# A change to a kernel

A Trainium2 kernel in Tile for eight cores. Each change is traced through the code before it is run; then its result is given, and at the end why.

## The inputs

From the reference program:

~~~python
kernel_name = 'mk_adaln_ffn_d1_seqx_r4_b4e9ee'
~~~

The reference program's inputs, by name, type and shape, before any split over the cores:

~~~text
x: bfloat16 [32, 64, 512]
cond_1024: bfloat16 [32, 256]
L0_cond_W3: bfloat16 [256, 512]
L0_cond_b3: bfloat16 [512]
L0_cond_W2: bfloat16 [512, 512]
L0_cond_b2: bfloat16 [512]
L0_ffn_W_fc: bfloat16 [2048, 512]
L0_ffn_W_proj: bfloat16 [512, 2048]
~~~

## The kernel

This version passes the check below.

~~~python
import concourse.bass as bass
import concourse.tile as tile
from concourse import mybir
from concourse.libnrt import PhysicalAddress, get_dma_mask_from_physical, logical_to_physical_core_id
from concourse.masks import make_identity
BF = mybir.dt.bfloat16
F32 = mybir.dt.float32
U16 = mybir.dt.uint16
ALU = mybir.AluOpType
ACT = mybir.ActivationFunctionType
ALL = ("core_a", "core_b", "hbm")
GROUPS = [list(range(8))]
POOL = mybir.EngineType.Pool
PIECES = [(0, 0, 512), (1, 0, 512)]
def chip_of(arm):
    me = arm.logical % 8
    phys = [logical_to_physical_core_id(arm.logical - me + r, arm.node_id_4, trn_type="TRN2") for r in range(8)]
    return me, [PhysicalAddress.from_phys(p) for p in phys]
def lowest(mask, n):
    got = 0
    while n:
        low = mask & -mask
        got, mask, n = got | low, mask ^ low, n - 1
    return got
def spread(me, cores):
    taken, masks = 0, {}
    for r in sorted(range(8), key=lambda r: get_dma_mask_from_physical(cores[me].phys, cores[r].phys).bit_count()):
        m = lowest(get_dma_mask_from_physical(cores[me].phys, cores[r].phys) & ~taken, 2)
        masks[r], taken = m, taken | m
    return masks
def input_shard_spec():
    return {
        "x": (ALL, None, None),
        "cond_1024": (ALL, None),
        "L0_ffn_W_fc": (ALL, None),
        "L0_ffn_W_proj": (None, ALL),
    }
def kernel(tc, ins, outs):
    nc = tc.nc
    out = outs[0]
    x, cond = ins["x"], ins["cond_1024"]
    W3, b3, W2, b2 = (ins["L0_cond_" + k] for k in ("W3", "b3", "W2", "b2"))
    wfc, wpj = ins["L0_ffn_W_fc"], ins["L0_ffn_W_proj"]
    with (
        tc.sbuf_pool(name="sb", bufs=1) as sb,
        tc.psum_pool(name="ps", bufs=5) as ps,
        tc.psum_pool(name="pso", bufs=1) as pso,
    ):
        wf = [sb.tile([128, 512], BF, name=f"wf{j}") for j in range(2)]
        wp = sb.tile([128, 4, 256], BF, name="wp")
        rows = sb.tile([16, 128], BF, name="rows")
        xt = sb.tile([128, 2, 512], BF, name="xt")
        W3t = sb.tile([128, 2, 512], BF, name="W3t")
        W2t = sb.tile([128, 4, 512], BF, name="W2t")
        for j in range(2):
            nc.sync.dma_start(out=wf[j][:], in_=wfc[j * 128:(j + 1) * 128, :])
        nc.scalar.dma_start(out=wp[:], in_=wpj.rearrange("(i p) h -> p i h", p=128))
        nc.gpsimd.dma_start(out=rows[0:8, :], in_=cond.rearrange("b (k p) -> (b k) p", p=128))
        nc.gpsimd.dma_start(out=rows[8:12, :], in_=b3.rearrange("(k p) -> k p", p=128))
        nc.gpsimd.dma_start(out=rows[12:16, :], in_=b2.rearrange("(k p) -> k p", p=128))
        nc.sync.dma_start(out=xt[:], in_=x.rearrange("b s d -> (b s) d").rearrange("(t p) d -> p t d", p=128))
        nc.scalar.dma_start(out=W3t[:], in_=W3.rearrange("(k p) d -> p k d", p=128))
        nc.sync.dma_start(out=W2t[:], in_=W2.rearrange("(k p) d -> p k d", p=128))
        nc.scalar.preload_act_table(ACT.Sqrt)
        ident = sb.tile([128, 128], BF, name="ident")
        make_identity(nc, ident[:])
        mix = sb.tile([128, 128], BF, name="mix")
        nc.vector.tensor_scalar(mix[:], ident[:], 64.0, None, op0=ALU.mult)
        for a in range(2):
            blk = mix[a * 64:(a + 1) * 64, a * 64:(a + 1) * 64]
            nc.vector.tensor_scalar(blk, blk, 1.0, None, op0=ALU.add)
        ones = sb.tile([128, 1], BF, name="ones")
        nc.vector.memset(ones[:], 1.0)
        def quantize(w, n, tag):
            g = n // 64
            ssum = sb.tile([128, g], F32, name="ssum" + tag)
            sc = sb.tile([128, g], BF, name="sc" + tag)
            hs = sb.tile([128, g], BF, name="hs" + tag)
            m = sb.tile([128, n], BF, name="m" + tag)
            ss = sb.tile([128, n], BF, name="ss" + tag)
            q = sb.tile([128, n], BF, name="q" + tag)
            a = sb.tile([128, n], BF, name="a" + tag)
            ag = a[:].rearrange("p (g e) -> p g e", e=64)
            nc.vector.tensor_scalar(a[:].bitcast(U16), w.bitcast(U16), 0x7FFF, None, op0=ALU.bitwise_and)
            nc.vector.tensor_reduce(ssum[:], ag, axis=mybir.AxisListType.X, op=ALU.add)
            nc.vector.tensor_scalar(sc[:], ssum[:], 1.0 / 64, 1e-8, op0=ALU.mult, op1=ALU.max)
            nc.vector.tensor_scalar(hs[:], sc[:], 0.5, None, op0=ALU.mult)
            scb = sc[:].bitcast(U16).unsqueeze(2).to_broadcast([128, g, 64])
            hsb = hs[:].unsqueeze(2).to_broadcast([128, g, 64])
            nc.vector.tensor_tensor(m[:].rearrange("p (g e) -> p g e", e=64), ag, hsb, op=ALU.is_gt)
            nc.vector.scalar_tensor_tensor(
                out=ss[:].bitcast(U16).rearrange("p (g e) -> p g e", e=64),
                in0=w.bitcast(U16).rearrange("p (g e) -> p g e", e=64), scalar=0x8000, in1=scb,
                op0=ALU.bitwise_and, op1=ALU.bitwise_or)
            nc.vector.tensor_tensor(q[:], m[:], ss[:], op=ALU.mult)
            return q
        mine = [sb.tile([128, n], BF, name=f"mine{c}") for c, n in enumerate((512, 512, 1024))]
        every = [sb.tile([128, 8, n], BF, name=f"every{c}") for c, n in enumerate((512, 512, 1024))]
        for j in range(2):
            q = quantize(wf[j][:], 512, f"f{j}")
            pt = ps.tile([128, 512], BF, name="pt", tag="work")
            for dk in range(4):
                nc.tensor.transpose(pt[:, dk * 128:(dk + 1) * 128], q[:, dk * 128:(dk + 1) * 128], ident[:])
            nc.scalar.copy(mine[j][:], pt[:])
        q = quantize(wp[:].rearrange("p i h -> p (i h)"), 1024, "p")
        for hk in range(2):
            pt = ps.tile([128, 512], BF, name="pt", tag="work")
            for i in range(4):
                nc.tensor.transpose(pt[:, i * 128:(i + 1) * 128],
                                    q[:, i * 256 + hk * 128:i * 256 + hk * 128 + 128], ident[:])
            nc.scalar.copy(mine[2][:, hk * 512:(hk + 1) * 512], pt[:])
        prow = ps.tile([128, 16], BF, name="prow", tag="work")
        nc.tensor.transpose(prow[:], rows[:], ident[0:16, 0:16])
        colT = sb.tile([128, 8], BF, name="colT")
        bias = sb.tile([128, 8], F32, name="bias")
        nc.vector.tensor_copy(colT[:], prow[:, 0:8])
        nc.vector.tensor_copy(bias[:], prow[:, 8:16])
        pq = ps.tile([128, 4, 4], F32, name="pq", tag="work")
        cq = colT[:].rearrange("p (b k) -> p k b", k=2)
        for dc in range(4):
            for k in range(2):
                nc.tensor.matmul(pq[:, dc, :], lhsT=W3t[:, k, dc * 128:(dc + 1) * 128], rhs=cq[:, k, :],
                                 start=(k == 0), stop=(k == 1))
        qe = sb.tile([128, 4, 4], F32, name="qe")
        for dc in range(4):
            nc.scalar.activation(qe[:, dc, :], pq[:, dc, :], ACT.Relu, bias=bias[:, dc:dc + 1])
        xx = sb.tile([128, 4, 256], BF, name="xx")
        for dc in range(4):
            px = ps.tile([128, 256], F32, name="px", tag="work")
            for t in range(2):
                nc.tensor.matmul(px[:, t * 128:(t + 1) * 128], lhsT=xt[:, t, dc * 128:(dc + 1) * 128],
                                 rhs=mix[:], start=True, stop=True)
            nc.vector.tensor_tensor(
                xx[:, dc, :].rearrange("p (b s) -> p b s", s=64),
                px[:].rearrange("p (b s) -> p b s", s=64),
                qe[:, dc, :].unsqueeze(2).to_broadcast([128, 4, 64]), op=ALU.mult)
        y = sb.tile([128, 4, 256], BF, name="y")
        for ec in range(4):
            py = ps.tile([128, 256], F32, name="py", tag="work")
            for dc in range(4):
                nc.tensor.matmul(py[:], lhsT=W2t[:, dc, ec * 128:(ec + 1) * 128], rhs=xx[:, dc, :],
                                 start=(dc == 0), stop=(dc == 3))
            nc.scalar.activation(y[:, ec, :], py[:], ACT.Relu, bias=bias[:, 4 + ec:5 + ec])
        with tc.collective(replica_groups=GROUPS, shared_outs=[e[:] for e in every], sems=3) as cc:
            for arm in tc.SwitchCoreId([POOL]):
                me, cores = chip_of(arm)
                masks = spread(me, cores)
                for c in range(3):
                    cc.remote_dma_fused([
                        bass.RemoteDMATransfer(
                            dma_engine_mask=masks[r], src=mine[c][:],
                            dst=bass.Dst(every[c][:, me, :], rid=cores[r].rid, pnc=cores[r].pnc,
                                         write_sem=cc.sems[c].sem))
                        for r in range(8)])
            for c in range(3):
                cc.wait_inc(cc.sems[c], 16, acquire=[every[c][:]])
        pss = pso.tile([128, 2], F32, name="pss")
        h2 = sb.tile([128, 16, 256], BF, name="h2")
        sq = sb.tile([128, 16, 256], BF, name="sq")
        for j in range(2):
            for s in range(8):
                c = j * 8 + s
                ph = ps.tile([128, 256], F32, name="ph", tag="work")
                for dk in range(4):
                    nc.tensor.matmul(ph[:], lhsT=every[j][:, s, dk * 128:(dk + 1) * 128], rhs=y[:, dk, :],
                                     start=(dk == 0), stop=(dk == 3))
                r = sb.tile([128, 256], BF, name="r", tag="r", bufs=3)
                nc.scalar.activation(r[:], ph[:], ACT.Relu)
                nc.vector.tensor_tensor(h2[:, c, :], r[:], r[:], op=ALU.mult)
                nc.gpsimd.tensor_tensor(sq[:, c, :], h2[:, c, :], h2[:, c, :], op=ALU.mult)
        rs = sb.tile([128, 2], F32, name="rs")
        ot = [sb.tile([128, c1 - c0], BF, name=f"ot{i}") for i, (t, c0, c1) in enumerate(PIECES)]
        fin = [sb.tile([128, 8, c1 - c0], BF, name=f"fin{i}") for i, (t, c0, c1) in enumerate(PIECES)]
        for t in range(2):
            for c in range(16):
                nc.tensor.matmul(pss[:, t:t + 1], lhsT=sq[:, c, t * 128:(t + 1) * 128], rhs=ones[:],
                                 start=(c == 0), stop=(c == 15))
            nc.vector.tensor_scalar(rs[:, t:t + 1], pss[:, t:t + 1], 1.0 / 2048, 1.1920928955078125e-07,
                                    op0=ALU.mult, op1=ALU.add)
            nc.scalar.activation(rs[:, t:t + 1], rs[:, t:t + 1], ACT.Sqrt)
            nc.vector.reciprocal(rs[:, t:t + 1], rs[:, t:t + 1])
        for i, (t, c0, c1) in enumerate(PIECES):
            po = pso.tile([128, c1 - c0], F32, name=f"po{i}")
            for c in range(16):
                nc.tensor.matmul(po[:], lhsT=h2[:, c, t * 128:(t + 1) * 128],
                                 rhs=every[2][:, c % 8, (c // 8) * 512 + c0:(c // 8) * 512 + c1],
                                 start=(c == 0), stop=(c == 15))
            nc.vector.scalar_tensor_tensor(out=ot[i][:], in0=po[:], scalar=rs[:, t:t + 1],
                                           in1=xt[:, t, c0:c1], op0=ALU.mult, op1=ALU.add)
        with tc.collective(replica_groups=GROUPS, shared_outs=[f[:] for f in fin], sems=len(PIECES)) as cc:
            for arm in tc.SwitchCoreId([POOL]):
                me, cores = chip_of(arm)
                if not me:
                    cc.wait_entry_barrier(synchronizes=[f[:] for f in fin])
                for i in range(len(PIECES)):
                    if me:
                        cc.remote_dma(fin[i][:, me, :], ot[i][:], remote_sem=cc.sems[i], pid=cores[0].pnc,
                                      routing_id=cores[0].rid,
                                      dma_engine_mask=lowest(get_dma_mask_from_physical(cores[me].phys, cores[0].phys), 8))
                    else:
                        cc.wait_inc(cc.sems[i], 7 * 8, acquire=[fin[i][:]])
        ov = out.rearrange("b s d -> (b s) d").rearrange("(r t p) d -> p r t d", r=8, p=128)
        first = nc.sync.partition_id() == 0
        for i, (t, c0, c1) in enumerate(PIECES):
            nc.sync.dma_start(out=ov[:, 0, t, c0:c1], in_=ot[i][:])
            nc.sync.dma_start(out=ov[:, 1:, t, c0:c1], in_=fin[i][:, 1:, :], cond=first,
                              bounds_check="skip_entire_dma")
~~~

## The check

Each version is built for the chip and then run in the instruction-level simulator with its race detector on. The run must end, and the outputs must be finite and agree with the reference within bounds. A version can fail by a data race, a semaphore race, a deadlock, NaN or inf, wrong values, a read of memory that it has not written, or a refusal by the build. The simulator fills memory that was never written with NaN and refuses most reads of bytes that still belong to an earlier tile. Tile gives a tile its slot at its first write; tiles of one tag take their slots in the order in which the code first writes them, while other ready work may be reordered; a deadlock over slots is found when the kernel is built.

## Change 1, to the kernel above

~~~diff
--- before.py
+++ after.py
@@ -11,7 +11,7 @@
 ALL = ("core_a", "core_b", "hbm")
 GROUPS = [list(range(8))]
 POOL = mybir.EngineType.Pool
-PIECES = [(0, 0, 512), (1, 0, 512)]
+PIECES = [(0, 0, 512), (1, 0, 256), (1, 256, 512)]
 def chip_of(arm):
     me = arm.logical % 8
     phys = [logical_to_physical_core_id(arm.logical - me + r, arm.node_id_4, trn_type="TRN2") for r in range(8)]
@@ -22,12 +22,6 @@
         low = mask & -mask
         got, mask, n = got | low, mask ^ low, n - 1
     return got
-def spread(me, cores):
-    taken, masks = 0, {}
-    for r in sorted(range(8), key=lambda r: get_dma_mask_from_physical(cores[me].phys, cores[r].phys).bit_count()):
-        m = lowest(get_dma_mask_from_physical(cores[me].phys, cores[r].phys) & ~taken, 2)
-        masks[r], taken = m, taken | m
-    return masks
 def input_shard_spec():
     return {
         "x": (ALL, None, None),
@@ -52,63 +46,57 @@
         xt = sb.tile([128, 2, 512], BF, name="xt")
         W3t = sb.tile([128, 2, 512], BF, name="W3t")
         W2t = sb.tile([128, 4, 512], BF, name="W2t")
+        ident = sb.tile([128, 128], BF, name="ident")
+        make_identity(nc, ident[:])
         for j in range(2):
             nc.sync.dma_start(out=wf[j][:], in_=wfc[j * 128:(j + 1) * 128, :])
-        nc.scalar.dma_start(out=wp[:], in_=wpj.rearrange("(i p) h -> p i h", p=128))
-        nc.gpsimd.dma_start(out=rows[0:8, :], in_=cond.rearrange("b (k p) -> (b k) p", p=128))
-        nc.gpsimd.dma_start(out=rows[8:12, :], in_=b3.rearrange("(k p) -> k p", p=128))
-        nc.gpsimd.dma_start(out=rows[12:16, :], in_=b2.rearrange("(k p) -> k p", p=128))
+        nc.sync.dma_start(out=wp[:], in_=wpj.rearrange("(i p) h -> p i h", p=128))
         nc.sync.dma_start(out=xt[:], in_=x.rearrange("b s d -> (b s) d").rearrange("(t p) d -> p t d", p=128))
-        nc.scalar.dma_start(out=W3t[:], in_=W3.rearrange("(k p) d -> p k d", p=128))
+        nc.sync.dma_start(out=W3t[:], in_=W3.rearrange("(k p) d -> p k d", p=128))
+        nc.sync.dma_start(out=rows[0:8, :], in_=cond.rearrange("b (k p) -> (b k) p", p=128))
+        nc.sync.dma_start(out=rows[8:12, :], in_=b3.rearrange("(k p) -> k p", p=128))
+        nc.sync.dma_start(out=rows[12:16, :], in_=b2.rearrange("(k p) -> k p", p=128))
         nc.sync.dma_start(out=W2t[:], in_=W2.rearrange("(k p) d -> p k d", p=128))
+        first = nc.sync.partition_id() == 0
         nc.scalar.preload_act_table(ACT.Sqrt)
-        ident = sb.tile([128, 128], BF, name="ident")
-        make_identity(nc, ident[:])
+        gmean = sb.tile([128, 128], BF, name="gmean")
+        nc.vector.memset(gmean[:], 0.0)
+        for a in range(2):
+            nc.vector.memset(gmean[a * 64:(a + 1) * 64, a * 64:(a + 1) * 64], 1.0 / 128)
+        ones = sb.tile([128, 1], BF, name="ones")
+        nc.vector.memset(ones[:], 1.0)
+        def quantize(blocks, dst):
+            pt = ps.tile([128, 512], BF, name="pt", tag="work")
+            for i, blk in enumerate(blocks):
+                nc.tensor.transpose(pt[:, i * 128:(i + 1) * 128], blk, ident[:])
+            a2 = sb.tile([128, 512], BF, name="a2", tag="a2", bufs=3)
+            sg = sb.tile([128, 512], BF, name="sg", tag="sg", bufs=3)
+            sc = sb.tile([128, 512], BF, name="sc", tag="sc", bufs=3)
+            m = sb.tile([128, 512], BF, name="m", tag="m", bufs=3)
+            nc.scalar.activation(a2[:], pt[:], ACT.Abs, scale=2.0)
+            pm = ps.tile([128, 512], F32, name="pm", tag="work")
+            nc.tensor.matmul(pm[:], lhsT=gmean[:], rhs=a2[:], start=True, stop=True)
+            nc.scalar.activation(sg[:], pt[:], ACT.Sign)
+            nc.vector.tensor_scalar(sc[:], pm[:], 1e-8, None, op0=ALU.max)
+            nc.vector.tensor_tensor(m[:], a2[:], sc[:], op=ALU.is_gt)
+            nc.vector.tensor_tensor(m[:], m[:], sg[:], op=ALU.mult)
+            nc.vector.tensor_tensor(dst, m[:], sc[:], op=ALU.mult)
+        mine = [sb.tile([128, 1024], BF, name=f"mine{c}") for c in range(2)]
+        every = [sb.tile([128, 8, 1024], BF, name=f"every{c}") for c in range(2)]
+        for j in range(2):
+            quantize([wf[j][:, k * 128:(k + 1) * 128] for k in range(4)], mine[0][:, j * 512:(j + 1) * 512])
+        for hk in range(2):
+            quantize([wp[:, i, hk * 128:(hk + 1) * 128] for i in range(4)], mine[1][:, hk * 512:(hk + 1) * 512])
+        with tc.collective(replica_groups=GROUPS, shared_outs=[e[:] for e in every], sems=2) as cc:
+            for c in range(2):
+                inc = cc.remote_dma_broadcast_einops(every[c][:], mine[c][:], remote_sem=cc.sems[c],
+                                                     repeat="R p f -> S p R f")
+                cc.wait_inc(cc.sems[c], inc, acquire=[every[c][:]])
         mix = sb.tile([128, 128], BF, name="mix")
         nc.vector.tensor_scalar(mix[:], ident[:], 64.0, None, op0=ALU.mult)
         for a in range(2):
             blk = mix[a * 64:(a + 1) * 64, a * 64:(a + 1) * 64]
             nc.vector.tensor_scalar(blk, blk, 1.0, None, op0=ALU.add)
-        ones = sb.tile([128, 1], BF, name="ones")
-        nc.vector.memset(ones[:], 1.0)
-        def quantize(w, n, tag):
-            g = n // 64
-            ssum = sb.tile([128, g], F32, name="ssum" + tag)
-            sc = sb.tile([128, g], BF, name="sc" + tag)
-            hs = sb.tile([128, g], BF, name="hs" + tag)
-            m = sb.tile([128, n], BF, name="m" + tag)
-            ss = sb.tile([128, n], BF, name="ss" + tag)
-            q = sb.tile([128, n], BF, name="q" + tag)
-            a = sb.tile([128, n], BF, name="a" + tag)
-            ag = a[:].rearrange("p (g e) -> p g e", e=64)
-            nc.vector.tensor_scalar(a[:].bitcast(U16), w.bitcast(U16), 0x7FFF, None, op0=ALU.bitwise_and)
-            nc.vector.tensor_reduce(ssum[:], ag, axis=mybir.AxisListType.X, op=ALU.add)
-            nc.vector.tensor_scalar(sc[:], ssum[:], 1.0 / 64, 1e-8, op0=ALU.mult, op1=ALU.max)
-            nc.vector.tensor_scalar(hs[:], sc[:], 0.5, None, op0=ALU.mult)
-            scb = sc[:].bitcast(U16).unsqueeze(2).to_broadcast([128, g, 64])
-            hsb = hs[:].unsqueeze(2).to_broadcast([128, g, 64])
-            nc.vector.tensor_tensor(m[:].rearrange("p (g e) -> p g e", e=64), ag, hsb, op=ALU.is_gt)
-            nc.vector.scalar_tensor_tensor(
-                out=ss[:].bitcast(U16).rearrange("p (g e) -> p g e", e=64),
-                in0=w.bitcast(U16).rearrange("p (g e) -> p g e", e=64), scalar=0x8000, in1=scb,
-                op0=ALU.bitwise_and, op1=ALU.bitwise_or)
-            nc.vector.tensor_tensor(q[:], m[:], ss[:], op=ALU.mult)
-            return q
-        mine = [sb.tile([128, n], BF, name=f"mine{c}") for c, n in enumerate((512, 512, 1024))]
-        every = [sb.tile([128, 8, n], BF, name=f"every{c}") for c, n in enumerate((512, 512, 1024))]
-        for j in range(2):
-            q = quantize(wf[j][:], 512, f"f{j}")
-            pt = ps.tile([128, 512], BF, name="pt", tag="work")
-            for dk in range(4):
-                nc.tensor.transpose(pt[:, dk * 128:(dk + 1) * 128], q[:, dk * 128:(dk + 1) * 128], ident[:])
-            nc.scalar.copy(mine[j][:], pt[:])
-        q = quantize(wp[:].rearrange("p i h -> p (i h)"), 1024, "p")
-        for hk in range(2):
-            pt = ps.tile([128, 512], BF, name="pt", tag="work")
-            for i in range(4):
-                nc.tensor.transpose(pt[:, i * 128:(i + 1) * 128],
-                                    q[:, i * 256 + hk * 128:i * 256 + hk * 128 + 128], ident[:])
-            nc.scalar.copy(mine[2][:, hk * 512:(hk + 1) * 512], pt[:])
         prow = ps.tile([128, 16], BF, name="prow", tag="work")
         nc.tensor.transpose(prow[:], rows[:], ident[0:16, 0:16])
         colT = sb.tile([128, 8], BF, name="colT")
@@ -141,19 +129,6 @@
                 nc.tensor.matmul(py[:], lhsT=W2t[:, dc, ec * 128:(ec + 1) * 128], rhs=xx[:, dc, :],
                                  start=(dc == 0), stop=(dc == 3))
             nc.scalar.activation(y[:, ec, :], py[:], ACT.Relu, bias=bias[:, 4 + ec:5 + ec])
-        with tc.collective(replica_groups=GROUPS, shared_outs=[e[:] for e in every], sems=3) as cc:
-            for arm in tc.SwitchCoreId([POOL]):
-                me, cores = chip_of(arm)
-                masks = spread(me, cores)
-                for c in range(3):
-                    cc.remote_dma_fused([
-                        bass.RemoteDMATransfer(
-                            dma_engine_mask=masks[r], src=mine[c][:],
-                            dst=bass.Dst(every[c][:, me, :], rid=cores[r].rid, pnc=cores[r].pnc,
-                                         write_sem=cc.sems[c].sem))
-                        for r in range(8)])
-            for c in range(3):
-                cc.wait_inc(cc.sems[c], 16, acquire=[every[c][:]])
         pss = pso.tile([128, 2], F32, name="pss")
         h2 = sb.tile([128, 16, 256], BF, name="h2")
         sq = sb.tile([128, 16, 256], BF, name="sq")
@@ -162,12 +137,12 @@
                 c = j * 8 + s
                 ph = ps.tile([128, 256], F32, name="ph", tag="work")
                 for dk in range(4):
-                    nc.tensor.matmul(ph[:], lhsT=every[j][:, s, dk * 128:(dk + 1) * 128], rhs=y[:, dk, :],
+                    nc.tensor.matmul(ph[:], lhsT=every[0][:, s, j * 512 + dk * 128:j * 512 + (dk + 1) * 128], rhs=y[:, dk, :],
                                      start=(dk == 0), stop=(dk == 3))
                 r = sb.tile([128, 256], BF, name="r", tag="r", bufs=3)
                 nc.scalar.activation(r[:], ph[:], ACT.Relu)
                 nc.vector.tensor_tensor(h2[:, c, :], r[:], r[:], op=ALU.mult)
-                nc.gpsimd.tensor_tensor(sq[:, c, :], h2[:, c, :], h2[:, c, :], op=ALU.mult)
+                nc.vector.tensor_tensor(sq[:, c, :], h2[:, c, :], h2[:, c, :], op=ALU.mult)
         rs = sb.tile([128, 2], F32, name="rs")
         ot = [sb.tile([128, c1 - c0], BF, name=f"ot{i}") for i, (t, c0, c1) in enumerate(PIECES)]
         fin = [sb.tile([128, 8, c1 - c0], BF, name=f"fin{i}") for i, (t, c0, c1) in enumerate(PIECES)]
@@ -183,7 +158,7 @@
             po = pso.tile([128, c1 - c0], F32, name=f"po{i}")
             for c in range(16):
                 nc.tensor.matmul(po[:], lhsT=h2[:, c, t * 128:(t + 1) * 128],
-                                 rhs=every[2][:, c % 8, (c // 8) * 512 + c0:(c // 8) * 512 + c1],
+                                 rhs=every[1][:, c % 8, (c // 8) * 512 + c0:(c // 8) * 512 + c1],
                                  start=(c == 0), stop=(c == 15))
             nc.vector.scalar_tensor_tensor(out=ot[i][:], in0=po[:], scalar=rs[:, t:t + 1],
                                            in1=xt[:, t, c0:c1], op0=ALU.mult, op1=ALU.add)
@@ -200,7 +175,6 @@
                     else:
                         cc.wait_inc(cc.sems[i], 7 * 8, acquire=[fin[i][:]])
         ov = out.rearrange("b s d -> (b s) d").rearrange("(r t p) d -> p r t d", r=8, p=128)
-        first = nc.sync.partition_id() == 0
         for i, (t, c0, c1) in enumerate(PIECES):
             nc.sync.dma_start(out=ov[:, 0, t, c0:c1], in_=ot[i][:])
             nc.sync.dma_start(out=ov[:, 1:, t, c0:c1], in_=fin[i][:, 1:, :], cond=first,
~~~

### Trace

1. The diff, hunk by hunk.
 - `PIECES` goes from two entries to three. It sets the count and widths of `ot`, `fin` and `po`, the semaphore count of the second collective, and the output stores.
 - `spread` is removed.
 - `ident` moves up. The loads of `wp`, `W3t` and `rows` move to `nc.sync`, and `first` moves up.
 - New `gmean`, with `ones` moved. `quantize(blocks, dst)` is rewritten: tags `a2`, `sg`, `sc`, `m` with `bufs=3`, and PSUM tiles `pt` and `pm` in tag `work`.
 - `mine` and `every` become two tiles each of 1024 columns per core. The first collective moves ahead of `mix` and uses `remote_dma_broadcast_einops` with two semaphores.
 - The old collective is removed.
 - The reads of `every[j]` become `every[0]` with a `j * 512` offset, and `every[2]` becomes `every[1]`. `sq` moves from `nc.gpsimd` to `nc.vector`.
 - The pools `ps` (`bufs=5`) and `pso` (`bufs=1`) are not in the diff and so stay as they were.

2. PSUM, since `PIECES` drives a PSUM name: how many banks do the pools hold? `ps` has one tag in use: `pt`, `pm`, `prow`, `pq`, `px`, `py` and `ph` all write `tag="work"`. The largest is `pm`, [128, 512] F32, which is 2048 bytes, one bank. Five slots make five banks.
 `pso` holds `pss = pso.tile([128, 2], F32, name="pss")`, one slot padded to a bank, and `po = pso.tile([128, c1 - c0], F32, name=f"po{i}")`. With the old list, i is 0 and 1: two names of 2048 bytes each, two banks. That total is 5 + 1 + 2 = 8.
 With the new list, i = 0 has width 512 (2048 bytes), i = 1 has width 256 (1024 bytes, padded to a bank), and i = 2 has width 256 (another padded bank). The total is 5 + 1 + 3 = 9 banks, 18 KiB per partition. The Trainium skill's PSUM page gives 8 banks of 2 KiB per partition, 16 KiB in all. This is over by one bank.

3. Could `po1` and `po2`, or all three, share a slot? They would if the tag followed the variable `po` rather than the `name`. The code itself has such tiles: `wf = [sb.tile([128, 512], BF, name=f"wf{j}") for j in range(2)]` sits in a pool with `bufs=1`. The same goes for `every`, `fin` and `ot`, whose tiles live together by design and differ only in `name`. Tiles with distinct names and no shared `tag=` or `offset=` therefore have distinct slots, and `po0`, `po1`, `po2` are three. None carries a `tag=`.

4. Could the half-wide pieces pack into one bank? Unpadded they would be 1024 + 1024 bytes, and the sum would be 10240 + 8 + 2048 + 1024 + 1024 = 14344 bytes, under 16384. But a PSUM tile is padded to one bank, and two live tiles never share one, so packing is not available. Nor can `pso` borrow from `ps`: both pools are opened in the same `with` and stay open to the end. The excess stands.

5. The loads. All of them go on `nc.sync`; `rows` is written by three loads to partitions 0–7, 8–11 and 12–15 and read whole by `nc.tensor.transpose(prow[:], rows[:], ident[0:16, 0:16])`. All 16 partitions are written before that read, and Tile adds the waits. `ident` is written by `make_identity` before the first transpose.

6. Is the new `quantize` arithmetic right? `pt` holds blocks transposed, so the 64-wide groups that lay along the row now lie along 64 partitions. `gmean` is 1/128 on the two diagonal 64×64 blocks and 0 elsewhere: the full memset comes first, then the two blocks, each over partitions starting at 0 or 64. `a2 = 2|w|`, so `pm` is sum(2|w|)/128 = sum|w|/64, the group mean, replicated over its group. `2|w| > mean` equals the old `|w| > mean / 2`. The result is mask × sign × scale; a zero weight has a false mask. Values agree up to summation order.

7. `quantize` slots and operands. Each call takes `pt` then `pm` from five slots; four calls take eight. Trip 0 uses slots 0 and 1, trip 1 uses 2 and 3, and trip 2 takes slot 4 and slot 0, which frees after `nc.scalar.activation(sg[:], pt[:], ACT.Sign)` of trip 0. Nothing in trip 0 waits on trip 2, so no cycle forms. `pm` is 512 F32 columns in one matmul, exactly one bank. `nc.vector.tensor_scalar(sc[:], pm[:], ...)` has one PSUM input; the three `tensor_tensor` calls read SBUF tiles starting at partition 0. The transposes write BF at unit step and even length, legal in PSUM.

8. The first collective. `mine[0]` is filled by j = 0 (0:512) and j = 1 (512:1024), `mine[1]` by hk = 0 and 1, all before the broadcast reads them. Semaphore c waits for the `inc` the call returns, then acquires `every[c]`. The body of `remote_dma_broadcast_einops` is not printed, so its arithmetic is left open; the two semaphores are separate. With the old block went its 16-count waits and `spread`, which has no remaining caller.

9. The moved reads. For j = 1, s = 7, dk = 3 the slice is `every[0][:, 7, 896:1024]`, matching column block 3 of `wf[1]`, last column 1023. For `every[1]`, c = 15 in piece (1, 256, 512) reads `[:, 7, 768:1024]`, in range. The layout hk × 512 + i × 128 matches the old `mine[2]`.

10. `sq` on `nc.vector`: both inputs are the same SBUF slice, legal, and the read of `h2` just written on that engine is ordered by Tile. The matmul of `pss` still follows it.

11. The second collective. `sems=len(PIECES)` is 3. Each of seven senders issues per piece a DMA over 8 engines, and the wait is `7 * 8` on `cc.sems[i]`, so i = 2 has its own semaphore with 56. The output slices 0:512, 0:256, 256:512 cover both t rows once. `first` uses `nc.sync.partition_id()` earlier; its value does not change.

12. SBUF shrinks in `quantize` scratch and keeps `every` at 32 KiB in all; growth is small and the total is far from 208 KiB.

13. Weighing. The only fault is the third `po` tile: nine padded banks asked of eight, fixed by shapes and pool sizes and met when pools are laid out at build, before anything runs. The unseen broadcast body is a lesser uncertainty that would only matter later. The forecast is a refusal by the build for lack of PSUM space.

Verdict before the run: the build refuses it (chance of passing: 4 in 100).

### Result

The version was refused by the build.

~~~text
ValueError: Not enough space for pool "pso" with 8 kb per partition, max_allocated=0 in MemoryType.PSUM. There was 3 banks left
Pool allocated at kernel.py:53
~~~

## Trying a fix

Step 4's excess, counted in step 2, is the fault. Pool "pso" needs 8 kb per partition, four 2 KiB banks: `pss`, `po0`, `po1` and `po2`. `ps` with `bufs=5` leaves "3 banks left" of eight. One `work` slot must go; the three output pieces can stay.

~~~diff
--- before.py
+++ after.py
@@ -38,5 +38,5 @@
     with (
         tc.sbuf_pool(name="sb", bufs=1) as sb,
-        tc.psum_pool(name="ps", bufs=5) as ps,
+        tc.psum_pool(name="ps", bufs=4) as ps,
         tc.psum_pool(name="pso", bufs=1) as pso,
     ):
~~~

Four `work` banks and four `pso` banks make exactly eight. `quantize` holds only `pt` and `pm` at once, and every later `work` tile is read out without needing a newer one, so four slots should not deadlock. The risk left is what the refusal hid: the unprinted body of `remote_dma_broadcast_einops`, its returned count, and the new rounding of group means. Those look sound, so a pass is likely. Chance of passing: 87 in 100.

The patched version passed the check.

The run confirms that four `work` banks and four `pso` banks build, and that the calls behind the refusal pass the check; the patched version was not run on a chip. The patch cures the excess and keeps the three pieces. It gives up one slot of overlap among `work` tiles. "One `work` slot must go" is too strong: `pss`, first written after the `ph` loop, could instead be allocated from `ps` with `tag="work"`, leaving `pso` its three `po` tiles, for 5 + 3 = 8 banks; that form was not run.

## Why change 1 failed

In a `bufs=1` PSUM pool every distinct name without a shared `tag=` or an `offset=` costs at least a whole padded bank, and the pools open together share the 8 banks of 2 KiB per partition that the Trainium skill's PSUM page gives. Before the change two entries in `PIECES` meant `po0` and `po1`, which with `pss` and the five `work` slots filled the 8 exactly. The build refuses the failing version, so it yields no program.

The trace in hindsight. The forecast was right. Step 2 decided it, and steps 3 and 4 closed the two ways out, a shared slot and unpadded packing; the size asked for `pso` settles both doubts. One remark in step 3 is wrong without harm: the tiles of `fin` and of `ot` differ in width as well as in `name`, which leaves the count of slots as it is. Step 8 left the unprinted body of `remote_dma_broadcast_einops` open; the refused build ran nothing and so could not test it, and the patched version, which leaves that call alone, passed.

To carry over. When a constant that lists output pieces grows, count the PSUM tiles named per piece: in a `bufs=1` pool each distinct name without a shared `tag=` or an `offset=` costs at least a whole padded bank however narrow it is, and the pools open together must fit 8.
